# A change to a kernel

A Trainium2 kernel in raw Bass. Each change is traced through the code before it is run; then its result is given, and at the end why.

## The inputs

From the reference program:

~~~python
kernel_name = 'mk_vit_tower_cls_d1_tok_img256_r4_f965d7'
~~~

The reference program's inputs, by name, type and shape:

~~~text
x: float32 [32, 64, 64, 3]
cls_tok: float32 [1, 1, 64]
L0_tok_fc0_w: float32 [3, 32]
L0_tok_fc0_b: float32 [32]
L0_tok_sw0: float32 [32, 32, 20, 20]
L0_tok_cw0: float32 [32, 32]
L0_tok_cb0: float32 [32]
L0_tok_sw1: float32 [32, 32, 20, 20]
L0_tok_cw1: float32 [32, 32]
L0_tok_cb1: float32 [32]
L0_tok_sw2: float32 [32, 32, 20, 20]
L0_tok_cw2: float32 [32, 32]
L0_tok_cb2: float32 [32]
L0_tok_sw3: float32 [32, 32, 20, 20]
L0_tok_cw3: float32 [32, 32]
L0_tok_cb3: float32 [32]
L0_tok_fc1_w: float32 [32, 64]
L0_tok_fc1_b: float32 [64]
L0_tok_fc2_w: float32 [64, 1]
L0_tok_fc2_b: float32 [1]
L0_attn_w_qkv: float32 [64, 192]
L0_attn_b_qkv: float32 [192]
L0_attn_w_proj: float32 [64, 64]
L0_attn_b_proj: float32 [64]
L0_ffn_gate_w: float32 [64, 64]
L0_ffn_lattice_weights: float32 [64, 64, 64]
L0_ffn_out_w: float32 [64, 64]
L0_ffn_out_b: float32 [64]
L0_ffn_ln_g: float32 [64]
L0_ffn_ln_b: float32 [64]
~~~

## The kernel

This version passes the check below. Parts that the changes do not touch are left out, as marked.

~~~python
from contextlib import ExitStack
import concourse.bass as bass
from concourse import mybir
NIMG, GRID, CH, MODES, LAYERS = 32, 64, 32, 20, 4
FC = 64
RI = 2
B4 = 4
NG = 4
GIMG = B4 * NG
PASSES = NIMG // GIMG
PIX = GRID * GRID
BANK = 512
KYG = MODES // B4
KXD = MODES // B4
MIXB = KYG * KXD
KOUT = RI * MODES
Q = 32
OCT = 8
NOCT = GIMG // OCT
ROUNDS = GIMG // 2
SPW = KYG * KOUT
N_MIX = (MIXB + 3) // 4
SETS = 2
RING = 4
SLOT = [0, 1, 2, 3, 0]
PARTS = [(0, 3), (3, KYG)]
FB = 4
BIAS = CH
DH0 = CH + 1
EH0 = DH0 + KOUT
TABLE = EH0 + 4 * Q
TOK = GRID + 1
HEADS, HD = 8, 8
EXPERTS, TOPK = 64, 6
RADIUS = 32
EPS = 1e-5
NT = NIMG * TOK
BC = 4
NC = NIMG // BC
CT = BC * TOK
NZ = 5
ZT = NT // NZ
VH = HD + 1
LW = EXPERTS + 2
SENTINEL = -3.0e38
LB = 8
LK = NIMG // LB
PAIRS = EXPERTS // 2
PROJECT_AT = [(k + 2) * PAIRS + 8 + 2 * i for k in range(LK - 1) for i in range(LB // BC)]
ADD_AT = [n + 2 for n in PROJECT_AT]
CENTRE_AT = [(k + 2) * PAIRS + 14 for k in range(LK - 1)]
FINISH_AT = [(k + 2) * PAIRS + 20 for k in range(LK - 1)]
ZR = 6
LN_STEP = 13
SELECTED = EXPERTS // 8
LAG = 3
TAIL_LOADS = 13
CONST_LOADS = 8
F32, BF16 = mybir.dt.float32, mybir.dt.bfloat16
ALU = mybir.AluOpType
ACT = mybir.ActivationFunctionType
AX = mybir.AxisListType
class Count:
    def __init__(self, sem, per_turn, unit=1, credit=0):
        self.sem, self.stride, self.unit, self.credit = sem, per_turn * unit, unit, credit
class Turns:
    def __init__(self, eng, name, counts):
        self.eng, self.strides = eng, sorted({c.stride for c in counts})
        self.base = {n: eng.alloc_register(f"{name}_{n}") for n in self.strides}
        self.value = eng.alloc_register(f"{name}_value")
        self.second = eng.alloc_register(f"{name}_second")
        for r in self.base.values():
            eng.reg_mov(r, 0)
    def wait(self, count, done):
        self.eng.reg_add(self.value, self.base[count.stride], done * count.unit + count.credit)
        self.eng.wait_ge(count.sem, self.value)
    def wait_both(self, count, done, other, other_done):
        self.eng.reg_add(self.value, self.base[count.stride], done * count.unit + count.credit)
        self.eng.reg_add(self.second, self.base[other.stride], other_done * other.unit + other.credit)
        self.eng.wait_ge(count.sem, self.value)
        self.eng.wait_ge(other.sem, self.second)
    def next(self):
        for n in self.strides:
            self.eng.reg_add(self.base[n], self.base[n], n)
def vit_kernel(nc, coords_w, coords_c, expand0, fc0_t, tables, spec_w, fc1_w, fc1_b, fc2_w, fc2_b,
# ... lines 86 to 89 left out
    with ctx:
        def sb(name, shape, dt=F32):
            return ctx.enter_context(nc.sbuf_tensor(name, shape, dt))
        def sem(name):
            return ctx.enter_context(nc.semaphore(name))
        X = sb("X", [128, NG, B4, 4, 4, GRID])
        XC = sb("XC", [128, GIMG, 2, GRID])
        WORK = sb("WORK", [128, 2 * 5120])
        SPEC = sb("SPEC", [128, KYG, MODES, RI * GIMG])
        SW = sb("SW", [128, RING, B4, MODES * CH])
        MIXED = sb("MIXED", [128, MIXB * 128])
# ... lines 101 to 103 left out
        XP = work[:, 0:4096].rearrange("p (s h u c v) -> p s h u c v", s=4, h=2, c=CH, v=2)
        Z = work[:, 4096:8192].rearrange("p (s y c v) -> p s y c v", s=4, c=CH, v=2)
        G = work[:, 0:8192].rearrange("p (s b h o v) -> p s b h o v", s=2, b=B4, o=CH, v=2)
        MODE = spec_mem[:, 0:2 * MODES * 2 * CH].rearrange("p (s k y o) -> p s k y o", s=2, y=2, o=2 * CH)
        FH = work[:, 4096:8192].rearrange("p (r n) -> p r n", n=BANK)
        HO = work[:, 8192:10240].rearrange("p (a b) -> p a b", a=4)
        DW = sb("DW", [128, 2, 2 * Q])
        EW = sb("EW", [128, 3 * GRID])
        ident = sb("ident", [128, 128])
        TABLES = sb("TABLES", [128, LAYERS, TABLE])
        NOW = sb("NOW", [128, TABLE])
# ... lines 115 to 121 left out
        WQKV, WP = sb("WQKV", [GRID, 3 * GRID]), sb("WP", [GRID, GRID])
        BQK, BV, BP = sb("BQK", [GRID, 2]), sb("BV", [TOK, GRID]), sb("BP", [TOK, GRID])
        GATE, WO, OB = sb("GATE", [GRID, EXPERTS]), sb("WO", [128, GRID]), sb("OB", [TOK, GRID])
        LNG, LNB = sb("LNG", [TOK, GRID]), sb("LNB", [TOK, GRID])
        HM = sb("HM", [GRID, HEADS])
        OUTSIDE = sb("OUTSIDE", [TOK, TOK])
        BAND4 = sb("BAND4", [TOK, 4 * TOK])
        T1 = work[:, 0:5120].rearrange("p (s a b) -> p s a b", s=2, a=KOUT)
        TR = work[:, 5120:10240].rearrange("p (r a b c) -> p r a b c", r=2, a=B4, b=MODES)
        PSALL = ctx.enter_context(nc.psum_tensor("PSALL", [128, 8, BANK], F32))
        PS = [PSALL[:, i, :] for i in range(8)]
# ... lines 133 to 135 left out
        NF = GIMG * FB
# ... lines 137 to 156 left out
        COLUMN_COUNTS = [xp_ready, c_full, z_ready]
        LAYER_COUNTS = [sp_full, sp_ready, mix_full, mix_ready, piece_used, ih_full, g_ready, x_full, x_ready, now_set
                        ] + piece_in + stored + loaded_first + loaded[1:]
        PASS_COUNTS = [c0_full, z0_ready, s0_full, s0_ready, w0_full, w0_ready, xw_in, xc_in,
                       fc1_full, fc1_ready, fc2_full, fc2_ready, ho_out]
        arena = X[:].rearrange("p g b q c w -> p (g b q c w)")
        H = arena[0:TOK, 0:2048].rearrange("p (b d) -> p b d", b=NIMG)
        Y = arena[0:TOK, 2048:6144].rearrange("p (b t d) -> p b t d", b=NIMG, t=2)
        TMP = arena[0:TOK, 6144:8192].rearrange("p (b d) -> p b d", b=NIMG)
        YT = arena[:, 8192:8192 + NT]
        QTW = arena[:, 10272:10272 + NT + 128]
        QT = QTW[0:GRID, 0:NT]
        KT = arena[0:GRID, 12352:12352 + NT]
        V = T1[0:TOK, 0].rearrange("p a b -> p (a b)")[:, 0:NIMG * HEADS * VH].rearrange("p (b h e) -> p b h e", b=NIMG, h=HEADS)
        VZ = T1[:, 0].rearrange("p a b -> p (a b)")
        O = T1[0:TOK, 1].rearrange("p a b -> p (a b)")[:, 0:2048].rearrange("p (b d) -> p b d", b=NIMG)
        modes_mem = TR.rearrange("p r a b c -> p (r a b c)")
        KMZ = modes_mem[:, 0:2 * HEADS * CT].rearrange("p (r h t) -> p r h t", r=2, h=HEADS)
        KM = KMZ[0:GRID]
        sw_mem = SW[:].rearrange("p a b c -> p (a b c)")
        HT = HEADS * TOK
        PR = sw_mem[0:TOK, 0:4 * HT].rearrange("p (r h t) -> p r h t", r=4, h=HEADS)
        PTZ = sw_mem[:, 4 * HT:6 * HT].rearrange("p (r h t) -> p r h t", r=2, h=HEADS)
        PT = PTZ[0:TOK]
        NV = TMP
        OT = MIXED[0:GRID, 0:2 * CT].rearrange("p (r t) -> p r t", r=2)
        LG = arena[0:TOK, 12352:12352 + NIMG * LW].rearrange("p (b e) -> p b e", b=NIMG)
        LR = MIXED[0:TOK, 0:NIMG * LW].rearrange("p (b e) -> p b e", b=NIMG)
        SC = arena[0:TOK, 10272:10272 + NIMG * EXPERTS].rearrange("p (b e) -> p b e", b=NIMG)
        SC2 = T1[0:TOK].rearrange("p s a b -> p (s a b)")[:, 0:2 * NIMG * EXPERTS].rearrange("p (b t e) -> p b t e", b=NIMG, t=2)
        ZX = modes_mem[:, NT:NT + ZR * ZT].rearrange("p (r t) -> p r t", r=ZR)
        LT = modes_mem[:, 0:NT]
        SHM = sw_mem[:, 0:NT // 2].bitcast(BF16)
        SLOZ = sw_mem[:, NT // 2:NT].bitcast(BF16)
        SLO = SLOZ[0:EXPERTS]
        REST = sw_mem[:, 6 * HT + 2048:6 * HT + 2048 + NT]
        WE = spec_mem[:, 0:EXPERTS // 2 * GRID].rearrange("p (e d) -> p e d", d=GRID)
        SEL = sw_mem[:, 6 * HT:6 * HT + 2048].bitcast(BF16).rearrange("p (e n) -> p e n", n=128)
        SQ = T1[0:TOK].rearrange("p s a b -> p (s a b)")[:, 0:NIMG * GRID].rearrange("p (b d) -> p b d", b=NIMG)
# ... lines 196 to 198 left out
        rden = sb("rden", [TOK, NIMG, HEADS])
        st = sb("st", [TOK, 4, NIMG])
        h_in, last_h_in, tail_w = sem("tokens_loaded"), sem("last_tokens_loaded"), sem("tail_weights_loaded")
        hidden_tokens = hid_scr.rearrange("p g b (h w) -> h (p g b) w", w=GRID)
        keys_zeroed, probs_zeroed = sem("lower_keys_zeroed"), sem("lower_probabilities_zeroed")
        we_in, sel_ready, zeros_set = sem("expert_weights_loaded"), sem("selector_ready"), sem("low_zeros_set")
        nv_full, nv_ready, em_ready, nw_ready = sem("outside_full"), sem("outside_ready"), sem("exp_max_ready"), sem("outside_weighed")
        ones_set = sem("ones_set")
        high_ready, rest_ready, mid_ready, lo_ready = sem("high_ready"), sem("rest_ready"), sem("middle_ready"), sem("low_ready")
        dve_step = sem("dve_step")
        var_ready, dev_ready = sem("variance_ready"), sem("deviation_ready")
        centred, squared, y_ready = sem("centred"), sem("squared"), sem("layernorm_ready")
        hb_ready, hl_ready, ob_ready = sem("residual_and_bias_ready"), sem("residual_and_shift_ready"), sem("output_bias_ready")
        chosen, weighed, ln_ready, scaled = sem("chosen"), sem("chosen_weighed"), sem("last_layernorm_ready"), sem("last_scaled")
        yt_full, yt_ready = sem("yt_full"), sem("yt_ready")
        q_full, q_ready = sem("q_full"), sem("q_ready")
        k_full, k_ready = sem("k_full"), sem("k_ready")
        v_full, v_ready = sem("v_full"), sem("v_ready")
        km_ready, s_full, s_ready = sem("masked_keys_ready"), sem("scores_full"), sem("scores_ready")
        max_ready, sub_ready, exp_ready = sem("max_ready"), sem("shifted_ready"), sem("exp_ready")
        pt_full, pt_ready = sem("pt_full"), sem("pt_ready")
        o_full, o_ready = sem("o_full"), sem("o_ready")
        ot_full, ot_ready = sem("ot_full"), sem("ot_ready")
        pj_full, pj_ready = sem("projected_full"), sem("projected_ready")
        lg_full, lg_ready = sem("logits_full"), sem("logits_ready")
        le_ready, lx_ready, sc_ready = sem("shifted_logits_ready"), sem("exp_logits_ready"), sem("expert_scores_ready")
# ... lines 225 to 229 left out
        SPR = [PSALL[:, 2 * i:2 * i + 2, 0:4 * TOK] for i in range(2)]
        PTP = PSALL[:, 4:6, 0:4 * TOK]
        def tail_sync(sp):
            sp.dma_start(H[1:TOK, NIMG - B4:], hidden_tokens[:, NIMG - B4:]).then_inc(last_h_in, 16)
            sp.dma_start(WE, w_expert).then_inc(we_in, 16)
            for k in range(LK):
                a = slice(k * LB, (k + 1) * LB)
                if k < LK - 1:
                    sp.wait_ge(out_ready, k + 1)
                else:
                    sp.wait_ge(last_ready, 1)
                sp.dma_start(out.rearrange("b t d -> t b d")[:, a], TMP[:, a]).then_inc(out_stored, 16)
            sp.wait_ge(out_stored, 16 * LK)
        def tail_tensor(pe):
            pe.wait_ge(tail_w, 16 * TAIL_LOADS)
            def transposes(c, src, width, dst, full):
                for i in range(BC):
                    m = pe.transpose(dst[0:width, i * TOK:(i + 1) * TOK], src(c * BC + i), ident[0:TOK, 0:TOK])
                m.then_inc(full, 1)
# ... lines 249 to 264 left out
            def outside_sums(c):
                pe.wait_ge(v_ready, c + 1)
                if c >= 2:
                    pe.wait_ge(nv_ready, c - 1)
                pe.matmul(PS[5 + c % 2][0:TOK, 0:BC * GRID].rearrange("p (b h e) -> p b h e", b=BC, h=HEADS), OUTSIDE[:],
                          V[:, c * BC:(c + 1) * BC, :, 0:HD], start=True, stop=True).then_inc(nv_full, 1)
            for c in range(NC + 2):
                if c < NC:
                    pe.wait_ge(y_ready, c * BC // LB + 1)
                    if c >= 2:
                        pe.wait_ge(yt_ready, c - 1)
# ... lines 276 to 302 left out
            def turn_probs(b):
                pe.wait_ge(exp_ready, b + 1)
                if b:
                    pe.wait_ge(pt_ready, b)
                for h in range(HEADS):
                    m = pe.transpose(PTP[0:TOK, h // 4, h % 4 * TOK:(h % 4 + 1) * TOK], PR[:, b % 4, h, :],
                                     ident[0:TOK, 0:TOK])
                m.then_inc(pt_full, 1)
            def values(b):
                pe.wait_ge(pt_ready, b + 1)
                if b % BC == 0 and b:
                    pe.wait_ge(o_ready, b // BC)
                for h in range(HEADS):
                    at, v = (b % BC * HEADS + h) * VH, (b * HEADS + h) * VH
                    m = pe.matmul(PS[6][0:TOK, at:at + HEADS * VH], PTZ[:, b % 2, h, :], VZ[:, v:v + HEADS * VH],
                                  start=True, stop=True)
                m.then_inc(o_full, 1)
            def turn_attended(c):
                pe.wait_ge(o_ready, c + 1)
                if c:
                    pe.wait_ge(pj_ready, c)
                transposes(c, lambda b: O[:, b, :], GRID, PS[7], ot_full)
            def project(c):
                pe.wait_ge(ot_ready, c + 1)
                for i in range(BC):
                    m = pe.matmul(PS[7][0:TOK, i * GRID:(i + 1) * GRID], OT[:, c % 2, i * TOK:(i + 1) * TOK], WP[:],
                                  start=True, stop=True)
                m.then_inc(pj_full, 1)
# ... lines 331 to 341 left out
            for c in range(NC + 1):
                if c < NC:
                    pe.wait_ge(y_ready, LK + c * BC // LB + 1)
                    if c >= 2:
                        pe.wait_ge(yt_ready, NC + c - 1)
# ... lines 347 to 366 left out
            def broadcast(n):
                z, ep = n // PAIRS, n % PAIRS
                if ep == 0:
                    chunks = -(-(z + 1) * ZT // CT)
                    pe.wait_ge(mid_ready, chunks)
                    pe.wait_ge(lo_ready, chunks)
                if n >= 4:
                    pe.wait_ge(zx_ready, n - 3)
                pe.matmul(PS[n % 4][:, 0:ZT], SEL[:, ep, :], SHM[:, z * ZT:(z + 1) * ZT], start=True, stop=False)
                pe.matmul(PS[n % 4][:, 0:ZT], SEL[:, ep, :], SLOZ[:, z * ZT:(z + 1) * ZT],
                          start=False, stop=True).then_inc(bc_full, 1)
            def expert_products(n):
                z, ep = n // PAIRS, n % PAIRS
                pe.wait_ge(zx_ready, n + 2)
                if ep == 0 and z >= 2:
                    pe.wait_ge(lt_ready, z - 1)
                for i in range(2):
                    m = pe.matmul(PS[4 + z % 2][64 * i:64 * i + GRID, 0:ZT], WE[:, ep + i, :], ZX[:, (n + i) % ZR, :],
                                  start=(ep == 0), stop=(ep == PAIRS - 2), tile_position=(0, 64 * i), skip_group_check=True)
                m.then_inc(zx_used, 1)
            def output_projection(c):
                pe.wait_ge(lt_ready, -(-(c + 1) * CT // ZT))
                if c == 0:
                    pe.wait_ge(rest_ready, NC)
                if c >= 2:
                    pe.wait_ge(f_ready, c - 1)
                for i in range(BC):
                    b = c * BC + i
                    m = pe.matmul(PS[6 + c % 2][0:TOK, i * GRID:(i + 1) * GRID], LT[:, b * TOK:(b + 1) * TOK], WO[:],
                                  start=True, stop=True)
                m.then_inc(f_full, 1)
# ... lines 398 to 407 left out
        def tail_scalar(act):
# ... lines 409 to 412 left out
            def feature_rows(c, rows, done):
                act.wait_ge(yt_full, done + c + 1)
                nc.scalar.copy(YT[0:rows, c * CT:(c + 1) * CT], PS[c % 2][0:rows, 0:CT]).then_inc(yt_ready, 1)
            def deviation(n, k):
                a = slice(k * LB, (k + 1) * LB)
                act.wait_ge(var_ready, n * LK + k + 1)
                nc.scalar.activation(st[:, 2, a], st[:, 1, a], ACT.Sqrt).then_inc(dev_ready, 1)
            deviation(0, 0)
            deviation(0, 1)
            feature_rows(0, GRID, 0)
            for k in range(2, LK):
                deviation(0, k)
            for c in range(NC):
                if c + 1 < NC:
# ... lines 427 to 433 left out
                if c:
                    outside_sums_out(act, c - 1)
            outside_sums_out(act, NC - 1)
            act.wait_ge(k_ready, NC)
            def mask_keys(c, heads):
                for h in heads:
                    nc.scalar.activation(KM[:, c % 2, h, :], KT[:, c * CT:(c + 1) * CT], ACT.Copy,
                                         scale=HM[:, h:h + 1]).then_inc(km_ready, 1)
            mask_keys(0, range(HEADS))
            for i in range(LN_STEP + (LK - 1) * LB + 3):
                if i < NIMG - BC:
                    c, r = i // BC, i % BC
                    if r == 0 and c:
                        act.wait_ge(s_full, c * BC)
                    mask_keys(c + 1, range(2 * r, 2 * r + 2))
                if 1 <= i <= NIMG:
                    b = i - 1
                    act.wait_ge(sub_ready, b + 1)
                    nc.scalar.activation(PR[:, b % 4], PR[:, b % 4], ACT.Exp).then_inc(exp_ready, 1)
                    if b % BC == BC - 1:
                        a = slice(b - BC + 1, b + 1)
                        nc.scalar.activation(emx[:, a], smx[:, a], ACT.Exp, scale=-1.0).then_inc(em_ready, 1)
                if i >= LAG and i - LAG < NIMG:
                    b = i - LAG
                    act.wait_ge(pt_full, b + 1)
                    if b >= 2:
                        act.wait_ge(o_full, b - 1)
                    nc.scalar.copy(PT[:, b % 2].rearrange("p (a h) t -> p a (h t)", a=2), PTP[0:TOK]).then_inc(pt_ready, 1)
                if i > LAG + 1 and (i - LAG - 2) % BC == BC - 1:
                    turn_out(act, (i - LAG - 2) // BC)
                if i >= LN_STEP + 2 and (i - LN_STEP - 2) % LB == 0:
                    deviation(1, (i - LN_STEP - 2) // LB)
            def exp_logits(k):
                a = slice(k * LB, (k + 1) * LB)
                act.wait_ge(le_ready, k + 1)
                nc.scalar.activation(SC[:, a], SC[:, a], ACT.Exp).then_inc(lx_ready, 1)
            for c in range(NC + 1):
                if c < NC:
                    feature_rows(c, 128, NC)
                if c:
                    a = slice((c - 1) * BC, c * BC)
                    act.wait_ge(lg_full, c)
                    nc.scalar.copy(LG[:, a, 0:EXPERTS],
                                   PS[2 + (c - 1) % 2][0:TOK, 0:BC * EXPERTS].rearrange("p (b e) -> p b e", b=BC)
                                   ).then_inc(lg_ready, 1)
                if c >= 4 and c % 2 == 0:
                    exp_logits(c // 2 - 2)
            def high_part(c):
                act.wait_ge(st_full, c + 1)
                nc.scalar.copy(SHM[:, c * CT:(c + 1) * CT], PS[6 + c % 2][:, 0:CT]).then_inc(high_ready, 1)
# ... lines 484 to 491 left out
            for z in range(NZ):
                if z >= 2:
                    deviation(2, z - 2)
                act.wait_ge(zx_used, (z + 1) * PAIRS // 2)
                nc.scalar.copy(LT[:, z * ZT:(z + 1) * ZT], PS[4 + z % 2][:, 0:ZT]).then_inc(lt_ready, 1)
            deviation(2, LK - 1)
        def outside_sums_out(act, c):
            act.wait_ge(nv_full, c + 1)
            nc.scalar.copy(NV[:, c * BC:(c + 1) * BC, :], PS[5 + c % 2][0:TOK, 0:BC * GRID].rearrange("p (b d) -> p b d", b=BC)
                           ).then_inc(nv_ready, 1)
        def turn_out(act, c):
            act.wait_ge(ot_full, c + 1)
            nc.scalar.copy(OT[:, c % 2, :], PS[7][0:GRID, 0:CT]).then_inc(ot_ready, 1)
        def tail_pool(pool):
            pool.wait_ge(tail_w, 16 * TAIL_LOADS)
            def square(n, k):
                a = slice(k * LB, (k + 1) * LB)
                pool.wait_ge(centred, n * LK + k + 1)
                nc.gpsimd.tensor_tensor(Y[:, a, 1, :] if n < 2 else SQ[:, a], TMP[:, a], TMP[:, a], ALU.mult).then_inc(squared, 1)
            for k in range(LK):
                square(0, k)
            nc.gpsimd.tensor_tensor(H, H, BP[:].unsqueeze(1).broadcast_to([TOK, NIMG, GRID]), ALU.add).then_inc(hb_ready, 1)
            def weigh_outside(c):
                a = slice(c * BC, (c + 1) * BC)
                pool.wait_ge(em_ready, c + 1)
                nc.gpsimd.tensor_tensor(NV[:, a].rearrange("p b (h e) -> p (b h) e", h=HEADS),
                                        NV[:, a].rearrange("p b (h e) -> p (b h) e", h=HEADS),
                                        emx[:, a].rearrange("p b h -> p (b h)").unsqueeze(2).broadcast_to([TOK, BC * HEADS, HD]),
                                        ALU.mult).then_inc(nw_ready, 1)
            pool.wait_ge(nv_ready, NC)
            for i in range(LN_STEP + (LK - 1) * LB + 2):
                if i < NIMG:
                    pool.wait_ge(max_ready, i + 1)
                    nc.gpsimd.tensor_tensor(PR[:, i % 4], PR[:, i % 4],
                                            smx[:, i, :].unsqueeze(2).broadcast_to([TOK, HEADS, TOK]),
                                            ALU.subtract).then_inc(sub_ready, 1)
                if i < 2 * SELECTED:
                    r, e = 64 * (i // SELECTED), i % SELECTED * 8
                    pool.wait_ge(sub_ready, i + 1)
                    nc.gpsimd.tensor_copy(SEL[r:r + EXPERTS].rearrange("p a n -> p (a n)").rearrange("p (e n) -> p e n", e=EXPERTS)[:, e:e + 8],
                                          ident[r:r + EXPERTS, r + e:r + e + 8].unsqueeze(2).broadcast_to([EXPERTS, 8, GRID])
                                          ).then_inc(sel_ready, 1)
                    pool.wait_ge(sel_ready, i + 1)
                if BC <= i <= NIMG and i % BC == min(1, NIMG - i):
                    weigh_outside(i // BC - 1)
                if i > LN_STEP and (i - LN_STEP - 1) % LB == 0:
                    square(1, (i - LN_STEP - 1) // LB)
            for k in range(LK):
                a = slice(k * LB, (k + 1) * LB)
                pool.wait_ge(chosen, k + 1)
                pool.wait_ge(lx_ready, k + 1)
                nc.gpsimd.tensor_tensor(SC[:, a], SC[:, a], TMP[:, a], ALU.mult).then_inc(weighed, 1)
            pool.wait_ge(weighed, LK)
            nc.gpsimd.memset(SLOZ[EXPERTS:128], 0.0).then_inc(zeros_set, 1)
            pool.wait_ge(zeros_set, 1)
            for c in range(NC):
                t = slice(c * CT, (c + 1) * CT)
                pool.wait_ge(lo_copied, c + 1)
                nc.gpsimd.tensor_tensor(SLO[:, t], REST[0:EXPERTS, t], SLO[:, t], ALU.subtract).then_inc(lo_ready, 1)
            whole = [TOK, NIMG, GRID]
            nc.gpsimd.tensor_tensor(H, H, LNB[:].unsqueeze(1).broadcast_to(whole), ALU.add).then_inc(hl_ready, 1)
            nc.gpsimd.tensor_tensor(SC, Y[:, :, 0, :], OB[:].unsqueeze(1).broadcast_to(whole), ALU.add).then_inc(ob_ready, 1)
            pool.wait_ge(hl_ready, 1)
            for k in range(LK):
                square(2, k)
                if k < LK - 1:
                    a = slice(k * LB, (k + 1) * LB)
                    pool.wait_ge(ln_ready, k + 1)
                    nc.gpsimd.tensor_tensor(TMP[:, a], TMP[:, a], LNG[:].unsqueeze(1).broadcast_to([TOK, LB, GRID]), ALU.mult
                                            ).then_inc(scaled, 1)
                    pool.wait_ge(scaled, k + 1)
                    nc.gpsimd.tensor_tensor(TMP[:, a], TMP[:, a], H[:, a], ALU.add).then_inc(out_ready, 1)
        def tail_vector(dve):
            steps = [0]
            def link(ins):
                steps[0] += 1
                ins.then_inc(dve_step, 1)
                dve.wait_ge(dve_step, steps[0])
            def over(x, n=LB):
                return x.unsqueeze(2).broadcast_to([TOK, n, GRID])
            def rows(x, n):
                return x.unsqueeze(1).broadcast_to([TOK, n, GRID])
            def centre(src, k):
                a = slice(k * LB, (k + 1) * LB)
                link(nc.vector.reduce_sum(st[:, 0, a], src[:, a], AX.X))
                link(nc.vector.tensor_scalar(st[:, 0, a], st[:, 0, a], 1.0 / GRID, None, ALU.mult))
                nc.vector.tensor_tensor(TMP[:, a], src[:, a], over(st[:, 0, a]), ALU.subtract).then_inc(centred, 1)
            def deviations(squares, n, k):
                a = slice(k * LB, (k + 1) * LB)
                dve.wait_ge(squared, n * LK + k + 1)
                link(nc.vector.reduce_sum(st[:, 1, a], squares[:, a], AX.X))
                nc.vector.tensor_scalar(st[:, 1, a], st[:, 1, a], 1.0 / GRID, EPS, ALU.mult, ALU.add).then_inc(var_ready, 1)
                dve.wait_ge(dev_ready, n * LK + k + 1)
                link(nc.vector.reciprocal(st[:, 3, a], st[:, 2, a]))
                return a
            dve.wait_ge(tail_w, 16 * TAIL_LOADS)
            dve.wait_ge(h_in, 32)
            for k in range(LK + 1):
                if k == LK - 1:
                    dve.wait_ge(last_h_in, 16)
                if k < LK:
                    centre(H, k)
                if k:
                    a = deviations(Y[:, :, 1, :], 0, k - 1)
                    nc.vector.tensor_tensor(Y[:, a, 0, :], TMP[:, a], over(st[:, 3, a]), ALU.mult).then_inc(y_ready, 1)
            nc.vector.memset(V[:, :, :, HD:VH], 1.0).then_inc(ones_set, 1)
            nc.vector.memset(KMZ[GRID:128], 0.0).then_inc(keys_zeroed, 1)
            nc.vector.memset(PTZ[GRID:128], 0.0).then_inc(probs_zeroed, 1)
            for c in range(NC):
                heads = lambda x: x.rearrange("p b (h e) -> p b h e", h=HEADS)
                dve.wait_ge(v_full, c + 1)
                nc.vector.tensor_tensor(V[:, c * BC:(c + 1) * BC, :, 0:HD],
                                        heads(PS[4][0:TOK, 0:BC * GRID].rearrange("p (b d) -> p b d", b=BC)),
                                        heads(rows(BV[:], BC)), ALU.add).then_inc(v_ready, 1)
            def attended(c):
                a = slice(c * BC, (c + 1) * BC)
                heads = lambda x: x.rearrange("p b (h e) -> p (b h) e", h=HEADS)
                sums = PS[6][0:TOK, 0:BC * HEADS * VH].rearrange("p (n e) -> p n e", e=VH)
                inverse = rden[:, a, :].rearrange("p b h -> p (b h)")
                dve.wait_ge(o_full, (c + 1) * BC)
                nc.vector.reciprocal(inverse.unsqueeze(2), sums[:, :, HD:VH])
                dve.wait_ge(nw_ready, c + 1)
                link(nc.vector.tensor_tensor(heads(O[:, a, :]), sums[:, :, 0:HD], heads(NV[:, a, :]), ALU.subtract))
                nc.vector.tensor_tensor(heads(O[:, a, :]), heads(O[:, a, :]),
                                        inverse.unsqueeze(2).broadcast_to([TOK, BC * HEADS, HD]), ALU.mult).then_inc(o_ready, 1)
            def residual(c):
                a = slice(c * BC, (c + 1) * BC)
                dve.wait_ge(pj_full, c + 1)
                if c == 0:
                    dve.wait_ge(hb_ready, 1)
                nc.vector.tensor_tensor(H[:, a, :], PS[7][0:TOK, 0:BC * GRID].rearrange("p (b d) -> p b d", b=BC),
                                        H[:, a, :], ALU.add).then_inc(pj_ready, 1)
            for i in range(LN_STEP + (LK - 1) * LB + 3):
                if i < NIMG:
                    dve.wait_ge(s_full, i + 1)
                    if i >= 4:
                        dve.wait_ge(pt_full, i - 3)
                    nc.vector.tensor_tensor(
                        PR[:, i % 4].rearrange("p (a h) t -> p a (h t)", a=2), SPR[i % 2][0:TOK],
                        BAND4[:].unsqueeze(1).broadcast_to([TOK, 2, 4 * TOK]), ALU.mult).then_inc(s_ready, 1)
                    dve.wait_ge(s_ready, i + 1)
                    nc.vector.reduce_max(smx[:, i, :], PR[:, i % 4], AX.X).then_inc(max_ready, 1)
                if LAG + 1 <= i <= NIMG + LAG and (i - LAG - 1) % BC == BC - 1:
                    attended((i - LAG - 1) // BC)
                if LAG + 2 < i < NIMG + LAG + 3 and (i - LAG - 3) % BC == BC - 1:
                    residual((i - LAG - 3) // BC)
                if i >= LN_STEP and (i - LN_STEP) % LB == 0:
                    k = (i - LN_STEP) // LB
                    dve.wait_ge(pj_ready, (k + 1) * LB // BC)
                    centre(H, k)
                if i >= LN_STEP + 2 and (i - LN_STEP - 2) % LB == 0:
                    k = (i - LN_STEP - 2) // LB
                    a = deviations(Y[:, :, 1, :], 1, k)
                    nc.vector.tensor_tensor(Y[:, a], TMP[:, a].unsqueeze(2).broadcast_to([TOK, LB, 2, GRID]),
                                            st[:, 3, a].unsqueeze(2).unsqueeze(3).broadcast_to([TOK, LB, 2, GRID]), ALU.mult
                                            ).then_inc(y_ready, 1)
            link(nc.vector.memset(LG[:, :, EXPERTS:LW], SENTINEL))
            def choose(k):
                a = slice(k * LB, (k + 1) * LB)
                dve.wait_ge(lg_ready, (k + 1) * LB // BC)
                for b in range(k * LB, (k + 1) * LB):
                    m = nc.vector.max(M8[:, b, :], LG[:, b, 0:EXPERTS])
                link(m)
                link(nc.vector.tensor_tensor(SC[:, a], LG[:, a, 0:EXPERTS],
                                             M8[:, a, 0:1].broadcast_to([TOK, LB, EXPERTS]), ALU.subtract))
                dve.sem_inc(le_ready, 1)
                link(nc.vector.memset(M8[:, a, TOPK:8], SENTINEL))
                for b in range(k * LB, (k + 1) * LB):
                    m = nc.vector.match_replace(LR[:, b, :], M8[:, b, :], LG[:, b, :], -SENTINEL)
                link(m)
                nc.vector.tensor_tensor(TMP[:, a], LR[:, a, 0:EXPERTS], LG[:, a, 0:EXPERTS], ALU.not_equal).then_inc(chosen, 1)
            def expert_scores(k):
                a = slice(k * LB, (k + 1) * LB)
                dve.wait_ge(weighed, k + 1)
                link(nc.vector.reduce_sum(st[:, 0, a], SC[:, a], AX.X))
                link(nc.vector.reciprocal(st[:, 3, a], st[:, 0, a]))
                for b in range(k * LB, (k + 1) * LB, BC):
                    a, twice = slice(b, b + BC), [TOK, BC, 2, EXPERTS]
                    nc.vector.tensor_tensor(SC2[:, a], SC[:, a].unsqueeze(2).broadcast_to(twice),
                                            st[:, 3, a].unsqueeze(2).unsqueeze(3).broadcast_to(twice), ALU.mult).then_inc(sc_ready, 1)
            def high_and_middle(k):
                for c in range(k * LB // BC, (k + 1) * LB // BC):
                    t = slice(c * CT, (c + 1) * CT)
                    dve.wait_ge(high_ready, c + 1)
                    nc.vector.tensor_tensor(REST[:, t], PS[6 + c % 2][:, 0:CT], SHM[:, t], ALU.subtract).then_inc(rest_ready, 1)
                    dve.wait_ge(rest_ready, c + 1)
                    nc.vector.tensor_copy(SHM[64:128, t], REST[64:128, t]).then_inc(mid_ready, 1)
# ... lines 679 to 685 left out
            F = SC
            def add_projection(c):
                a = slice(c * BC, (c + 1) * BC)
                if c == 0:
                    dve.wait_ge(ob_ready, 1)
                dve.wait_ge(f_full, c + 1)
                nc.vector.tensor_tensor(F[:, a, :], PS[6 + c % 2][0:TOK, 0:BC * GRID].rearrange("p (b d) -> p b d", b=BC),
                                        F[:, a, :], ALU.add).then_inc(f_ready, 1)
            def centre_last(k):
                dve.wait_ge(f_ready, (k + 1) * LB // BC)
                centre(F, k)
            def finish_last(k):
                a = deviations(SQ, 2, k)
                nc.vector.tensor_tensor(TMP[:, a], TMP[:, a], over(st[:, 3, a]), ALU.mult).then_inc(ln_ready, 1)
            for n in range(NZ * PAIRS):
                z = n // PAIRS
# ... lines 702 to 718 left out
            link(nc.vector.tensor_tensor(TMP[:, a], TMP[:, a], rows(LNG[:], LB), ALU.mult))
            nc.vector.tensor_tensor(TMP[:, a], TMP[:, a], H[:, a], ALU.add).then_inc(last_ready, 1)
        block = ctx.enter_context(nc.Block())
        @block.sync
# ... lines 723 to 730 left out
            def load_piece(kyg, layer):
                slot = SLOT[kyg]
                if slot in SLOT[:kyg]:
                    turn.wait(piece_used, SLOT.index(slot) + 1)
                else:
                    turn.wait(piece_used, -SLOT[::-1].index(slot))
                for j in range(B4):
                    r = 64 * (j // 2) + j % 2
                    sp.dma_start(pieces[slot][r:64 * (j // 2) + 64:2, j, :],
                                 spec_w[bass.ds(layer, 1), kyg, j].rearrange("l c n -> (l c) n")
                                 ).then_inc(piece_in[slot].sem, 16)
            modes = spec_scr.rearrange("k r b (y o) -> (k r) y b o", o=2 * CH)
            def load_modes(n, ky, count):
                for b in range(B4):
                    r = 64 * (b // 2)
                    sp.dma_start(MODE[r:r + KOUT, n % 2, ky, b % 2, :], modes[:, ky, n * B4 + b]).then_inc(count.sem, 16)
# ... lines 747 to 787 left out
        def _(pe):
# ... lines 789 to 794 left out
            def dft_columns(s):
                for i in range(2):
                    for h in range(2):
                        for j in range(2):
                            for p in range(4):
                                m = pe.matmul(w_bank[p][64 * j:64 * j + 64, 256 * i:256 * i + 256], DW[Q * p:Q * p + Q, h, :],
                                              XP[Q * p:Q * p + Q, s + i, h, 4 * j:4 * j + 4].rearrange("p u c v -> p c u v"),
                                              start=(h == 0), stop=(h == 1), skip_group_check=True, tile_position=(Q * p, 64 * j))
                return m
            def columns(r):
                cols.wait(xp_ready, 2 * r + 2)
                if r == 0:
                    turn.wait(x_ready, 0)
                else:
                    cols.wait(z_ready, 2 * r)
                dft_columns(2 * r % 4).then_inc(c_full.sem, 1)
            def dft_rows(bank, at, s):
                for kyg in range(KYG):
                    m = pe.matmul(bank[:, at + kyg * KOUT:at + kyg * KOUT + 128],
                                  Z[:, s, 2 * kyg:2 * kyg + 2].rearrange("p y c v -> p (y c v)"), NOW[:, DH0:DH0 + 128],
                                  start=True, stop=True)
                return m
# ... lines 817 to 829 left out
            def forward():
                columns(0)
                for r in range(ROUNDS):
                    rows(2 * r)
                    if r + 1 < ROUNDS:
                        columns(r + 1)
                    rows(2 * r + 1)
# ... lines 837 to 934 left out
            def keep_busy(count):
                for i in range(count):
                    pe.matmul(spec_bank[0][:, :], ident[:], work[:, 4096:4096 + BANK], start=True, stop=True)
# ... lines 938 to 991 left out
            def spectrum(r):
                turn.wait(sp_full, r + 1)
                nc.scalar.copy(
                    SPEC[:].rearrange("p k x (r b) -> p (k x) r b", r=RI)[:, :, :, 2 * r:2 * r + 2].rearrange("p n r b -> p b n r"),
                    spec_bank[r % 2][:, 0:2 * SPW].rearrange("p (b n r) -> p b n r", b=2, r=RI)
                ).then_inc(sp_ready.sem, 1)
            def mixed():
                for j in range(N_MIX):
                    turn.wait(mix_full, j + 1)
                    if j == 0:
                        turn.wait_both(stored[0], 0, stored[1], 0)
                    w = min(BANK, MIXB * 128 - j * BANK)
                    nc.scalar.copy(MIXED[:, j * BANK:j * BANK + w].rearrange("p (n o v) -> p n v o", o=CH, v=2),
                                   mix_bank[j % 2][:, 0:w].rearrange("p (n v o) -> p n v o", o=CH, v=2)).then_inc(mix_ready.sem, 1)
            def activated(n, t, p):
                turn.wait(x_full, 4 * n + 2 * t + p + 1)
                nc.scalar.activation(
                    X[:, n].rearrange("p b (z d) c w -> p d z b (c w)", z=2)[:, p, :, :, 2 * t * GRID:2 * (t + 1) * GRID],
                    PSALL[:, 2 * p:2 * p + 2, :].rearrange("p z (b n) -> p z b n", b=B4),
                    ACT.Gelu, bias=NOW[:, BIAS:BIAS + 1]).then_inc(x_ready.sem, 1)
            def layer(first):
                if first:
                    passes.wait(s0_full, 1)
                    nc.scalar.copy(S0[:], spec_bank[0][:, 0:NOCT * SPW]).then_inc(s0_ready.sem, 1)
                for r in range(ROUNDS):
                    spectrum(r)
                mixed()
                turn.wait(now_set, 1)
                for n in range(NG):
                    for t in range(SETS):
                        for p in range(2):
                            activated(n, t, p)
# ... lines 1024 to 1045 left out
            def set_tables(l):
                turn.wait(x_ready, 0)
                nc.vector.tensor_copy(NOW[:], TABLES[:, bass.ds(l, 1), :].rearrange("p o n -> p (o n)")).then_inc(now_set.sem, 1)
            def pixels_onto_partitions(k):
                n, b = k // B4, k % B4
                if k == 0:
                    turn.wait(x_full, 12 - 4 * NG)
                turn.wait(x_ready, 4 * (n + 1) - 4 * NG)
                if k >= 4:
                    cols.wait(c_full, (k - 4) // 2 + 1)
                nc.vector.transpose(XP[:, k % 4].rearrange("p h u c v -> p (h u) v c"),
                                    X[:, n, b].rearrange("p q c (h w) -> p h (q c) w", h=2)).then_inc(xp_ready.sem, 1)
            def rows_onto_partitions(b, s):
                return nc.vector.transpose(
                    Z[:, s].rearrange("p y c v -> p c y v"),
                    PSALL[:, 0:4, 256 * b:256 * b + 256].rearrange("p k (c g) -> p c k g", c=CH))
            def inverse_rows_out(n, y, x):
                if x == 0:
                    turn.wait(ih_full, 2 * n + y + 1)
                    if n >= 2 and y == 0:
                        turn.wait(x_full, 4 * (n - 1))
                nc.vector.transpose(G[:, n % 2, 2 * x + y].rearrange("p h o v -> p o h v"),
                                    PSALL[:, 4 + 2 * x:6 + 2 * x, :].rearrange("p k (h o v) -> p (k h) o v", o=CH, v=2)
                                    .rearrange("p h o v -> p o h v")
                                    ).then_inc(g_ready.sem, 1)
# ... lines 1071 to 1112 left out
        def _(pool):
            nc.gpsimd.memset(SW[:], 0.0).then_inc(ring_zeroed, 1)
            pool.wait_ge(ring_zeroed, 1)
            for dst, src in [(WQKV, w_qkv), (BQK, b_qk), (BV, b_v), (WP, w_proj), (BP, b_proj), (GATE, gate_w),
                             (WO, out_w), (OB, out_b), (LNG, ln_g), (LNB, ln_b), (HM, head_mask),
                             (OUTSIDE, outside), (BAND4, band4)]:
                pool.dma_start(dst[:], src).then_inc(tail_w, 16)
            tail_pool(pool)
def row_of(layer, p, q, c):
    return 16 * p + 4 * q + c if layer % 2 else 4 * p + 16 * q + c
def constants():
# ... lines 1124 to 1152 left out
    return {
        "dft_w": dft_w.reshape(128, 2, 2 * Q).astype(f), "rows": rows,
        "head_mask": np.kron(np.eye(HEADS, dtype=f), np.ones((HD, 1), f)),
        "outside": 1 - band, "band4": np.tile(band * f(HD ** -0.5), (1, 4)),
        "idft_w": np.pad(idft_w.reshape(128, GRID), ((0, 0), (GRID, GRID))).astype(f), "ident": np.eye(128, dtype=f),
    }
def layout(inputs):
# ... lines 1160 to 1181 left out
    for l in range(LAYERS):
        table[:, l, 0:CH], table[:, l, BIAS] = np.tile(tok[f"cw{l}"].T, (4, 1)), np.tile(tok[f"cb{l}"], 4)
# ... lines 1184 to 1188 left out
    d["fc1_w"] = np.tile(tok["fc1_w"], (B4, 1))
    d["fc1_b"] = np.tile(tok["fc1_b"], 2)[:, None]
# ... lines 1191 to 1198 left out
    every = lambda v: np.tile(v, (TOK, 1))
    d["b_v"], d["b_proj"] = every(att["b_qkv"][2 * GRID:]), every(att["b_proj"])
    d["gate_w"], d["out_w"] = ffn["gate_w"].T, np.tile(ffn["out_w"].T, (2, 1))
    d["w_expert"] = ffn["lattice_weights"].reshape(EXPERTS // 2, 128, GRID).transpose(1, 0, 2)
    d["out_b"], d["ln_g"], d["ln_b"] = every(ffn["out_b"]), every(ffn["ln_g"]), every(ffn["ln_b"])
    d["cls_rows"] = np.tile(a["cls_tok"].reshape(1, 1, GRID), (1, NIMG, 1))
    return {k: np.ascontiguousarray(v) for k, v in d.items()}
INS = ["coords_w", "coords_c", "expand0", "fc0_t", "tables", "spec_w", "fc1_w", "fc1_b", "fc2_w", "fc2_b",
       "w_qkv", "b_qk", "b_v", "w_proj", "b_proj", "gate_w", "w_expert", "out_w", "out_b", "ln_g", "ln_b", "cls_rows",
       "head_mask", "outside", "band4", "dft_w", "idft_w", "ident"]
def program(nc, arrays):
    args = [nc.dram_tensor(f"in_{n}", arrays[n].shape, F32, kind="ExternalInput").ap() for n in INS]
    args.append(nc.dram_tensor("spec_scr", (MODES, RI, GIMG, MODES * CH), F32).ap())
    args.append(nc.dram_tensor("hid_scr", (PASSES, NG, B4, PIX), F32).ap())
    args.append(nc.dram_tensor("out", (NIMG, TOK, GRID), F32, kind="ExternalOutput").ap())
    vit_kernel(nc, *args)
def kernel(**inputs):
    import concourse.bacc as bacc
    from concourse.bass_utils import run_bass_kernel_spmd
    nc = bacc.Bacc("TRN2", target_bir_lowering=False, num_devices=1)
    arrays = layout(inputs)
    program(nc, arrays)
    r = run_bass_kernel_spmd(nc, [{f"in_{n}": arrays[n] for n in INS}], core_ids=[0])
    return r.results[0]["out"]
~~~

## The check

Each version is built for the chip and then run in the instruction-level simulator with its race detector on. The run must end, and the outputs must be finite and agree with the reference within bounds. A version can fail by a data race, a semaphore race, a deadlock, NaN or inf, wrong values, a read of memory that it has not written, or a refusal by the build. The simulator fills memory that was never written with NaN and refuses most reads of bytes that still belong to an earlier tile.

## Change 1, to the kernel above

~~~diff
--- before.py
+++ after.py
@@ -209,6 +209,8 @@
         var_ready, dev_ready = sem("variance_ready"), sem("deviation_ready")
         centred, squared, y_ready = sem("centred"), sem("squared"), sem("layernorm_ready")
         hb_ready, hl_ready, ob_ready = sem("residual_and_bias_ready"), sem("residual_and_shift_ready"), sem("output_bias_ready")
+        sum_ready, mean_ready, square_sum_ready = sem("sums_ready"), sem("means_ready"), sem("square_sums_ready")
+        inverse_ready, half_ready = sem("inverse_deviations_ready"), sem("first_half_normalized")
         chosen, weighed, ln_ready, scaled = sem("chosen"), sem("chosen_weighed"), sem("last_layernorm_ready"), sem("last_scaled")
         yt_full, yt_ready = sem("yt_full"), sem("yt_ready")
         q_full, q_ready = sem("q_full"), sem("q_ready")
@@ -440,7 +442,7 @@
                     nc.scalar.activation(KM[:, c % 2, h, :], KT[:, c * CT:(c + 1) * CT], ACT.Copy,
                                          scale=HM[:, h:h + 1]).then_inc(km_ready, 1)
             mask_keys(0, range(HEADS))
-            for i in range(LN_STEP + (LK - 1) * LB + 3):
+            for i in range(LN_STEP + LK * LB):
                 if i < NIMG - BC:
                     c, r = i // BC, i % BC
                     if r == 0 and c:
@@ -461,8 +463,8 @@
                     nc.scalar.copy(PT[:, b % 2].rearrange("p (a h) t -> p a (h t)", a=2), PTP[0:TOK]).then_inc(pt_ready, 1)
                 if i > LAG + 1 and (i - LAG - 2) % BC == BC - 1:
                     turn_out(act, (i - LAG - 2) // BC)
-                if i >= LN_STEP + 2 and (i - LN_STEP - 2) % LB == 0:
-                    deviation(1, (i - LN_STEP - 2) // LB)
+                if i >= LN_STEP + 7 and (i - LN_STEP - 7) % LB == 0:
+                    deviation(1, (i - LN_STEP - 7) // LB)
             def exp_logits(k):
                 a = slice(k * LB, (k + 1) * LB)
                 act.wait_ge(le_ready, k + 1)
@@ -519,7 +521,7 @@
                                         emx[:, a].rearrange("p b h -> p (b h)").unsqueeze(2).broadcast_to([TOK, BC * HEADS, HD]),
                                         ALU.mult).then_inc(nw_ready, 1)
             pool.wait_ge(nv_ready, NC)
-            for i in range(LN_STEP + (LK - 1) * LB + 2):
+            for i in range(LN_STEP + LK * LB):
                 if i < NIMG:
                     pool.wait_ge(max_ready, i + 1)
                     nc.gpsimd.tensor_tensor(PR[:, i % 4], PR[:, i % 4],
@@ -534,8 +536,8 @@
                     pool.wait_ge(sel_ready, i + 1)
                 if BC <= i <= NIMG and i % BC == min(1, NIMG - i):
                     weigh_outside(i // BC - 1)
-                if i > LN_STEP and (i - LN_STEP - 1) % LB == 0:
-                    square(1, (i - LN_STEP - 1) // LB)
+                if i > LN_STEP and (i - LN_STEP - 3) % LB == 0:
+                    square(1, (i - LN_STEP - 3) // LB)
             for k in range(LK):
                 a = slice(k * LB, (k + 1) * LB)
                 pool.wait_ge(chosen, k + 1)
@@ -621,7 +623,7 @@
                     dve.wait_ge(hb_ready, 1)
                 nc.vector.tensor_tensor(H[:, a, :], PS[7][0:TOK, 0:BC * GRID].rearrange("p (b d) -> p b d", b=BC),
                                         H[:, a, :], ALU.add).then_inc(pj_ready, 1)
-            for i in range(LN_STEP + (LK - 1) * LB + 3):
+            for i in range(LN_STEP + LK * LB + 3):
                 if i < NIMG:
                     dve.wait_ge(s_full, i + 1)
                     if i >= 4:
@@ -635,16 +637,33 @@
                     attended((i - LAG - 1) // BC)
                 if LAG + 2 < i < NIMG + LAG + 3 and (i - LAG - 3) % BC == BC - 1:
                     residual((i - LAG - 3) // BC)
-                if i >= LN_STEP and (i - LN_STEP) % LB == 0:
-                    k = (i - LN_STEP) // LB
-                    dve.wait_ge(pj_ready, (k + 1) * LB // BC)
-                    centre(H, k)
-                if i >= LN_STEP + 2 and (i - LN_STEP - 2) % LB == 0:
-                    k = (i - LN_STEP - 2) // LB
-                    a = deviations(Y[:, :, 1, :], 1, k)
-                    nc.vector.tensor_tensor(Y[:, a], TMP[:, a].unsqueeze(2).broadcast_to([TOK, LB, 2, GRID]),
-                                            st[:, 3, a].unsqueeze(2).unsqueeze(3).broadcast_to([TOK, LB, 2, GRID]), ALU.mult
-                                            ).then_inc(y_ready, 1)
+                if i >= LN_STEP:
+                    k, step = (i - LN_STEP) // LB, (i - LN_STEP) % LB
+                    a, past = slice(k * LB, (k + 1) * LB), slice((k - 1) * LB, k * LB)
+                    if k < LK and step == 0:
+                        dve.wait_ge(pj_ready, (k + 1) * LB // BC)
+                        nc.vector.reduce_sum(st[:, 0, a], H[:, a], AX.X).then_inc(sum_ready, 1)
+                    if k < LK and step == 1:
+                        dve.wait_ge(sum_ready, k + 1)
+                        nc.vector.tensor_scalar(st[:, 0, a], st[:, 0, a], 1.0 / GRID, None, ALU.mult).then_inc(mean_ready, 1)
+                    if k < LK and step == 2:
+                        dve.wait_ge(mean_ready, k + 1)
+                        nc.vector.tensor_tensor(TMP[:, a], H[:, a], over(st[:, 0, a]), ALU.subtract).then_inc(centred, 1)
+                    if k < LK and step == 5:
+                        dve.wait_ge(squared, LK + k + 1)
+                        nc.vector.reduce_sum(st[:, 1, a], Y[:, a, 1, :], AX.X).then_inc(square_sum_ready, 1)
+                    if k < LK and step == 6:
+                        dve.wait_ge(square_sum_ready, k + 1)
+                        nc.vector.tensor_scalar(st[:, 1, a], st[:, 1, a], 1.0 / GRID, EPS, ALU.mult, ALU.add).then_inc(var_ready, 1)
+                    if k and step == 0:
+                        dve.wait_ge(dev_ready, LK + k)
+                        nc.vector.reciprocal(st[:, 3, past], st[:, 2, past]).then_inc(inverse_ready, 1)
+                    if k and step in (1, 2):
+                        at = slice((k - 1) * LB + (step - 1) * BC, (k - 1) * LB + step * BC)
+                        dve.wait_ge(inverse_ready, k)
+                        nc.vector.tensor_tensor(Y[:, at], TMP[:, at].unsqueeze(2).broadcast_to([TOK, BC, 2, GRID]),
+                                                st[:, 3, at].unsqueeze(2).unsqueeze(3).broadcast_to([TOK, BC, 2, GRID]), ALU.mult
+                                                ).then_inc(half_ready if step == 1 else y_ready, 1)
             link(nc.vector.memset(LG[:, :, EXPERTS:LW], SENTINEL))
             def choose(k):
                 a = slice(k * LB, (k + 1) * LB)
~~~

### Trace

1. The hunks, in order.
   - Five semaphores are added: `sum_ready`, `mean_ready`, `square_sum_ready`, `inverse_ready`, `half_ready`.
   - The ScalarE loop goes from 40 trips to `LN_STEP + LK * LB` = 13 + 32 = 45. `deviation(1, k)` moves from i = 15+8k to i = 20+8k; it touches `st[:, 1]`, `st[:, 2]`, `var_ready` and `dev_ready`.
   - The GpSimd loop goes from 39 to 45 trips. `square(1, k)` moves from i = 14+8k to i = 16+8k; it touches `TMP`, `Y[:, a, 1]`, `centred` and `squared`.
   - The VectorE loop goes from 40 to 48 trips. The second layernorm becomes steps 0, 1, 2, 5, 6 of a group, then steps 0, 1, 2 of the next; it touches `st`, `TMP`, `H`, `Y`. The `Y` write is split into halves of 4 images.

2. Trip counts. VectorE covers i = 13..47, so k = 0..4, with i = 45, 46, 47 as k = 4, steps 0, 1, 2. The `k < LK` guards keep `a = slice(32, 40)` unused there, and `past` = 24:32. ScalarE fires at 20, 28, 36, 44, all below 45. GpSimd fires at 16, 24, 32, 40. At i = 14 and 15 the remainder is 6 and 7, so no negative k appears. Each group runs exactly once on each engine.

3. Semaphore values. Phase 0 gives `centred`, `squared`, `var_ready`, `dev_ready` and `y_ready` 4 each.
   - k = 0: step 2 (i = 15) makes `centred` 5; the pool waits for 4+0+1 = 5 and makes `squared` 5; step 5 (i = 18) waits for `LK + k + 1` = 5; step 6 (i = 19) makes `var_ready` 5; ScalarE waits for 5 at i = 20; VectorE at i = 21 has k = 1 and waits for `LK + k` = 5.
   - k = 3: `centred` 8 at i = 39, the pool at 40, step 5 at 42, `var_ready` 8 at 43, ScalarE at 44, reciprocal at 45 waits for 4+4 = 8.
   - `inverse_ready` is waited at k, the number of reciprocals issued so far, and `y_ready` again ends at 8. The values agree.

4. Can the later ScalarE wait close a cycle? At i = 20 ScalarE ends with `var_ready` 5, from VectorE trip 19. That trip needs `s_full` 20, `pt_full` 16, `attended(3)` (`o_full` 16, hence `pt_ready` 16, ScalarE trip 18; `nw_ready` 4, pool trip 17), and `square_sum_ready`. None of these needs ScalarE trip 20. In the other direction, VectorE trip 21 waits for `dev_ready` 5 at the end of ScalarE trip 20. ScalarE there needs `turn_out(3)`, so `ot_full` 4, which rests on `o_ready` 4 from VectorE trip 19. Trip 21 already needed that `turn_out(3)` for `residual(3)`, which stands ahead of the new wait. The left-out parts of the TensorE schedule therefore face the same demand. The same alignment recurs at trips 29 (`residual(5)`) and 37 (`residual(7)`); trip 45 comes after all attention.

5. Can the pool's wait cycle? Pool trip 16 needs `centred` 5 from VectorE trip 15. Trip 15 runs `attended(2)`, needing `nw_ready` 3 from `weigh_outside(2)` at pool trip 13. Middle: trip 24 needs VectorE 23, where `attended(4)` needs `weigh_outside(4)` at pool trip 21. Trip 32 runs `weigh_outside(7)` first, which needs `em_ready` 8 from ScalarE trip 32; that trip gives it before its `turn_out(6)`, and its predecessor waits reach only VectorE 27. Then `square(1, 2)` needs VectorE 31, whose `attended(6)` uses `weigh_outside(6)` at trip 29. No loop forms.

6. Are same-engine reads-after-writes covered? The Trainium skill's VectorE page warns that the drain does not make a back-to-back read safe. Sum to mean: `dve.wait_ge(sum_ready, k + 1)`. Mean to subtraction: `mean_ready`. Squares' sum to variance: `square_sum_ready`. Reciprocal to both multiplies: `inverse_ready`. `TMP[:, past]`, written at step 2, is read one group later; the step-5 wait on `squared` stands behind the pool's wait on `centred`, so that write is complete. `H` is covered by `pj_ready` of `(k + 1) * LB // BC`. Each replaced `link` has its own wait.

7. `TMP` is also `NV`. Does step 2 overwrite attention data still needed? Group k covers chunks 2k and 2k+1, last read by `attended(2k+1)` at trip 11+8k, whose reading instruction is linked; step 2 comes at 15+8k. Later `NV` chunks use other images. Between step 2 and the multiply, nothing printed writes `TMP[:, past]`; `choose`, which does, begins after the loop.

8. `Y[:, at]` overwrites the squares in `Y[:, a, 1]`. The pool's write is closed by `squared`, and the reduction's read by `square_sum_ready`. The first-layernorm `Y` had to be transposed before the scores, and the write now happens later than before. The `st` rows are per image, so group k+1's sum and group k's reciprocal do not meet: `st[:, 0, a]` against `st[:, 3, past]`.

9. `half_ready` is never waited on. Could TensorE see `y_ready` while the first half is unfinished? The halves are images 8k..8k+3 at step 1 and 8k+4..8k+7 at step 2. The second half carries `y_ready` and follows on the same VectorE queue, which the Trainium skill calls strict FIFO, with each held op starting only when the pipe has emptied. Both halves, and the `centred` subtraction between them, start at partition 0 of SBUF, but the "held" rule compares quadrants, so strictness does not follow from that alone. Between the halves `dve.wait_ge(mean_ready, k + 1)` covers the mean, issued before the first half, and not the first half. For k = 4 nothing separates them but trip order. The semaphore fires on completion, and one VectorE pipe retires in order; the kernel's `choose` loop, with `link(m)` on only its last `max`, rests on that same property. This suspicion closes on in-order completion of one engine's stream.

10. Operands: `[TOK, BC, 2, GRID]` against broadcasts of the same shape, all F32 SBUF with partitions from 0; legal for VectorE. The semaphore total cannot be formed, since lines are left out; growth is five.

11. Python names: `a` ends the loop as `slice(32, 40)`, where before it ended as 24:32. The closing `link(nc.vector.tensor_tensor(TMP[:, a], ...` uses `a`, and its preceding lines 702–718 are left out. The inline final layernorm needs `deviations(SQ, 2, LK - 1)`, which returns `a`; the printed lines show no reliance on the old value, so no fault can be claimed.

12. Weighing. Counts, trips and hazards close; no fault is established. The riskiest new access is TensorE's read of the first `Y` half under `y_ready`, closed by the second half being later on the same engine and carrying `.then_inc(half_ready if step == 1 else y_ready, 1)`. The residual doubt is the leaked name `a`. The forecast is a pass.

Verdict before the run: it passes the check (chance of passing: 88 in 100).

### Result

The version deadlocked.

~~~text
DeadlockException: Deadlock detected!
simulate(): machine quiescent with 37 timeline(s) still parked — deadlock:
  core 0 I-3819: parked on SemWait { wait: SyncWait { sync_type: semaphore, id: 178, ant_name: Some("yt_ready"), wait_mode: sem_ge_imm, wait_value: Some(9), wait_reg: None }, receive_overhead_ns: 29 }
  core 0 I-520: parked on SemWait { wait: SyncWait { sync_type: semaphore, id: 213, ant_name: Some("out_ready"), wait_mode: sem_ge_imm, wait_value: Some(1), wait_reg: None }, receive_overhead_ns: 0 }
  core 0 I-5538: parked on SemWait { wait: SyncWait { sync_type: semaphore, id: 195, ant_name: Some("ot_full"), wait_mode: sem_ge_imm, wait_value: Some(9), wait_reg: None }, receive_overhead_ns: 8 }
[cut]
~~~

## Trying a fix

The printed part of the cut message has a wait for `ot_full` at 9, one for `yt_ready` at 9 and one for `out_ready` at 1. `turn_out(act, c)` waits for `c + 1`, so the first is chunk 8; `NC` is 8 and chunks end at 7. Its guard in `tail_scalar` has no upper bound: chunk 7 comes at i = 36, chunk 8 at i = 40. The old 40 trips ended at 39; the new `range(LN_STEP + LK * LB)` reaches 40, and would ask for chunk 9 at 44. ScalarE parks before `feature_rows`, which raises `yt_ready`, starving TensorE and then the output. The longer range must stay for `deviation(1, 3)` at 44, so the guard needs the end. The other printed guards in the three lengthened loops are bounded or fire only for existing groups.

~~~diff
--- before.py
+++ after.py
@@ -462,5 +462,5 @@
                         act.wait_ge(o_full, b - 1)
                     nc.scalar.copy(PT[:, b % 2].rearrange("p (a h) t -> p a (h t)", a=2), PTP[0:TOK]).then_inc(pt_ready, 1)
-                if i > LAG + 1 and (i - LAG - 2) % BC == BC - 1:
+                if LAG + 1 < i < NIMG + LAG + 2 and (i - LAG - 2) % BC == BC - 1:
                     turn_out(act, (i - LAG - 2) // BC)
                 if i >= LN_STEP + 7 and (i - LN_STEP - 7) % LB == 0:
~~~

With the bound at 37, `turn_out` runs at i = 8, 12, ..., 36, exactly eight times, and ScalarE goes on to `deviation(1, 3)` at 44 and then to the logits. No semaphore or memory is added. What the deadlock may have hidden is a race on the first half of `Y`, covered only by the later `y_ready`, or use of the leaked name `a` in left-out lines. The kernel already relies on VectorE completing in order, so the first risk looks small. Chance of passing: 89 in 100.

The patched version passed the check.

The pass confirms that the unbounded guard was the fault and that nothing behind it fails this check; the patched version was not run on a chip. The calls of `turn_attended`, which raise `ot_full`, stand in left-out lines; that they stop at eight is inferred from `NC` and fits the message, where the wait for 9 is never met. The patch cures the fault: it removes only the turns of chunks 8 and 9, which do not exist, adds no wait and gives up no part of the change. An earlier end of the loop would not do, because `deviation(1, 3)` needs trip 44.

## Why change 1 failed

A wait is sound only if its producer runs often enough to reach the awaited count, and a guard with no upper end is held to the existing chunks by the trip count alone. The rule comes from the code's arithmetic and the message. Before the change, the end of the loop at trip 39 kept `turn_out` within the existing chunks. A chip would hang too: the Trainium skill's debugging page lists unsatisfiable semaphore waits as a cause of hangs.

The trace in hindsight. Step 2 went wrong. It recounted the longer loops only for the moved layernorm work ("ScalarE fires at 20, 28, 36, 44") and concluded "Each group runs exactly once". It assumed that the other statements in the loop stop by themselves.

`mask_keys`, the exponentials and the `PT` copies are bounded by `NIMG`; VectorE's `attended` and `residual` and GpSimd's `weigh_outside` are bounded too. Putting each added trip into the guard of `turn_out` as well would have shown the extra call.

Step 4 handled `turn_out(3)` and then dismissed the rest with "trip 45 comes after all attention", although ScalarE trip 40 stands before it. Step 3's "ScalarE at 44" giving `dev_ready` 8 is therefore false: that trip is not reached. So is its claim that `y_ready` ends at 8, and with it step 12's "Counts, trips and hazards close".

Step 5's "its predecessor waits reach only VectorE 27" is also wrong, though no cycle follows from it: the exponential of ScalarE trip 32 waits for `sub_ready` 32, which needs `max_ready` 32 from VectorE trip 31.

Step 9 rests in-order completion partly on another loop of the kernel. The patched version keeps those lines and passed.

To carry over. When a change lengthens a software-pipelined loop, run every conditional in its body for the added trips, not only the moved ones. A guard with no upper bound may have been stopped only by the old trip count.
